# A change to a kernel

A Trainium2 kernel in Tile for eight cores. Each change is traced through the code before it is run; then its result is given, and at the end why.

## The inputs

From the reference program:

~~~python
kernel_name = 'mk_audio_tower_d1_tok_audfeat512_r4_936d05'
~~~

The reference program's inputs, by name, type and shape, before any split over the cores:

~~~text
x: bfloat16 [64, 32, 250]
L0_tok_W_ve: bfloat16 [128, 32]
L0_tok_b_ve: bfloat16 [128]
L0_tok_W_lin: bfloat16 [128, 128]
L0_tok_b_lin: bfloat16 [128]
L0_attn_w_qkv: bfloat16 [384, 128]
L0_attn_w_out: bfloat16 [128, 128]
L0_attn_b_out: bfloat16 [128]
L0_ffn_attn_w: bfloat16 [128, 1]
L0_ffn_attn_b: bfloat16 [1]
L0_ffn_gate_w: bfloat16 [128, 8]
L0_ffn_gate_b: bfloat16 [8]
L0_ffn_w1: bfloat16 [8, 128, 512]
L0_ffn_b1: bfloat16 [8, 512]
L0_ffn_w2: bfloat16 [8, 512, 128]
L0_ffn_b2: bfloat16 [8, 128]
~~~

## The kernel

This version passes the check below. Lines that stand in the diff are not repeated here, as marked.

~~~python
import math
from contextlib import ExitStack
import numpy as np
import ml_dtypes
import concourse.bass as bass
import concourse.tile as tile
from concourse import mybir
from concourse.libnrt import (
    PhysicalAddress,
    get_dma_mask_from_physical,
    logical_to_physical_core_id,
)
F32 = mybir.dt.float32
BF = mybir.dt.bfloat16
U32 = mybir.dt.uint32
ACTF = mybir.ActivationFunctionType
ALU = mybir.AluOpType
AX = mybir.AxisListType
T = 250
HT = 125
D = 128
NB = 8
NH = 8
NE = 8
ALPHA = 0.1
DECAY = -math.log(0.9)
EPS = 1e-5
def input_shard_spec():
    return {"x": (("core_a", "core_b", "hbm"), None, None)}
def _smoothing():
    a = np.zeros((T, T))
    a[0, 0] = 1.0
    for t in range(1, T):
        a[t] = (1 - ALPHA) * a[t - 1]
        a[t, t] += ALPHA
    m = 0.5 * (a + a[::-1, ::-1])
    d = np.zeros((T, T))
    for t in range(1, T):
        d[t, t] = 1.0
        d[t, t - 1] = -1.0
    return m @ d
def _consts():
    p = np.arange(128)
    eye = np.eye(128)
    cen = eye - 1.0 / 128
    mdt = _smoothing().T
    md = np.zeros((128, 2, T))
    md[:HT] = mdt.reshape(2, HT, T).transpose(1, 0, 2)
    diag = np.zeros((128, HT))
    k = np.arange(HT)
    diag[:HT] = np.exp(DECAY * np.maximum(k[:, None] - k[None, :], 0))
    q = np.arange(T)
    fq = np.zeros((128, T))
    fk = np.zeros((128, T))
    for j in range(4):
        r = 32 * j + 16
        fq[r] = 1.0
        fk[r] = np.where(q < HT, -q, 0)
        fq[r + 1] = (q >= HT)
# ... lines 60 to 70 stand in the diff
    PE, DVE, ACT, POOL, SP = nc.tensor, nc.vector, nc.scalar, nc.gpsimd, nc.sync
    out = outs[0]
    ca_np, cb_np = _consts()
    ca_d = nc.inline_tensor(ca_np, name="const_a")
    cb_d = nc.inline_tensor(cb_np, name="const_b")
    with ExitStack() as st:
        cp = st.enter_context(tc.sbuf_pool(name="consts", bufs=1))
        wk = st.enter_context(tc.sbuf_pool(name="work", bufs=2))
        ps_sc = st.enter_context(tc.psum_pool(name="ps_sc", bufs=2))
        ps_o = st.enter_context(tc.psum_pool(name="ps_o", bufs=1))
        ps_m = st.enter_context(tc.psum_pool(name="ps_m", bufs=3))
        def mt(shape, dt, name):
            return ps_m.tile(shape, dt, name=name, tag="m")
        nc.scalar.preload_act_table_set("exp_and_others")
        x_sb = cp.tile([128, 2, T], BF, name="x_sb")
        SP.dma_start(out=x_sb[:], in_=ins["x"][:, :, :].rearrange("(g b) c t -> (b c) g t", g=2))
        ca = cp.tile([128, 256 + 2 * T], BF, name="ca")
        ACT.dma_start(out=ca[:], in_=ca_d[:, :])
        ident = ca[:, 0:128]
        cen = ca[:, 128:256]
        mdt = ca[:, 256:].rearrange("p (c t) -> p c t", c=2)
        wlin = cp.tile([128, 128], BF, name="wlin")
        ACT.dma_start(out=wlin[:], in_=ins["L0_tok_W_lin"][:, :])
        wve = cp.tile([128, 32], BF, name="wve")
# ... lines 95 to 106 stand in the diff
            SP.dma_start(out=bcol[:, i:i + 1], in_=ins[nm][:].rearrange("(p o) -> p o", o=1))
        wout = cp.tile([128, 128], BF, name="wout")
        SP.dma_start(out=wout[:], in_=ins["L0_attn_w_out"][:, :])
        aw = cp.tile([128, 1], BF, name="aw")
        SP.dma_start(out=aw[:], in_=ins["L0_ffn_attn_w"][:, :])
        gw_b = cp.tile([128, NE], BF, name="gw_b")
        SP.dma_start(out=gw_b[:], in_=ins["L0_ffn_gate_w"][:, :])
        gb_b = cp.tile([128, NE], BF, name="gb_b")
        SP.dma_start(
            out=gb_b[:],
# ... lines 117 to 142 stand in the diff
        hbufs = []
        for i in range(NH_BUF):
            hb = cp.tile([128, 4, 256], BF, name=f"hbuf{i}")
            POOL.memset(hb[:, :, T:256], 0.0)
# ... lines 147 to 156 stand in the diff
        DVE.tensor_copy(wl[:], wl_ps[:])
        wve4 = cp.tile([128, 4, 32], BF, name="wve4")
        DVE.tensor_copy(wve4[:], wve[:].unsqueeze(1).to_broadcast([128, 4, 32]))
        w2_ps = mt([128, 256], F32, "w2_ps")
# ... lines 161 to 172 stand in the diff
                PE.matmul(
                    xs_ps[:, g, :], lhsT=xT[:, c, g, :], rhs=mdt[0:HT, c, :],
                    start=(g == 0 and c == 0), stop=(c == 1), skip_group_check=True,
# ... lines 176 to 193 stand in the diff
        PE.matmul(bt_ps[:, 1:2], lhsT=wl[:, 0:128], rhs=bcol[:, 0:1], start=False, stop=False, skip_group_check=True)
        PE.matmul(bt_ps[:, 1:2], lhsT=ident, rhs=bcol[:, 1:2], start=False, stop=False, skip_group_check=True)
        PE.matmul(bt_ps[:, 1:2], lhsT=ident, rhs=bcol[:, 2:3], start=False, stop=True, skip_group_check=True)
        btok = cp.tile([128, 2], BF, name="btok")
        DVE.tensor_copy(btok[:], bt_ps[:, 0:2])
        bc_ps = mt([128, 2], F32, "bc_ps")
# ... lines 200 to 221 stand in the diff
                    PE.matmul(
# ... lines 223 to 234 stand in the diff
                    PE.matmul(
                        rb_ps[:, i, c * HT:(c + 1) * HT],
# ... lines 237 to 250 stand in the diff
                b = 2 * p + i
                PE.matmul(
# ... lines 253 to 261 stand in the diff
            for g in range(2):
                PE.matmul(
# ... lines 264 to 270 stand in the diff
            )
            qp = qpads[b % NQ]
            for j in range(4):
                POOL.tensor_copy(qp[32 * j:32 * j + 32, :, j, :], q_sb[32 * j:32 * j + 32, :, :])
            k_ps = mt([128, 2, T], F32, "k_ps")
            for g in range(2):
                PE.matmul(
# ... lines 278 to 325 stand in the diff
            DVE.tensor_tensor(
# ... lines 327 to 335 stand in the diff
            r_ps = mt([128, 2, T], F32, "r_ps")
            for i in range(2):
                b = 2 * p + i
                PE.matmul(r_ps[:, i, :], lhsT=w2p[:, b % 4, 128:256], rhs=xs[:, b // 4, :],
# ... lines 340 to 364 stand in the diff
                    accum_out=pl[:, i:i + 1],
# ... lines 366 to 386 stand in the diff
                    )
                    SP.dma_start(
# ... lines 389 to 423 stand in the diff
            DVE.reciprocal(rden[:], den[:])
            if total is None:
                DVE.scalar_tensor_tensor(out=dst, in0=th[:], scalar=1.0, in1=rden[:], op0=ALU.add, op1=ALU.mult)
            else:
                DVE.scalar_tensor_tensor(out=dst, in0=th[:], scalar=1.0, in1=rden[:], op0=ALU.add, op1=ALU.mult,
                                         accum_out=total)
        def ffn_hidden(b, k):
# ... lines 431 to 443 stand in the diff
                    h_ps[:, :, 0:500].rearrange("p a (j t) -> p a j t", j=2), ACTF.Gelu,
                )
# ... lines 446 to 452 stand in the diff
                for c in range(4):
                    PE.matmul(
# ... lines 455 to 465 stand in the diff
                          start=(j == 0), stop=False, skip_group_check=True)
                PE.matmul(r_ps[:, j, :], lhsT=attnT[b][:, j::2], rhs=wo[:, 0:128],
# ... lines 468 to 481 stand in the diff
        R0 = [sum(RN[:r]) for r in range(len(RN))]
        o_sb = [cp.tile([HT, n, 256], BF, name=f"o_sb{r}") for r, n in enumerate(RN)]
        gath = [cp.tile([HT, 8, n, 256], BF, name=f"gath{r}") for r, n in enumerate(RN)]
        out_v = out[:, :, :].rearrange("(r b) (p j) o -> p r b (j o)", r=8, j=2)
        def round_of(b):
            return max(r for r in range(len(RN)) if R0[r] <= b)
# ... lines 488 to 497 stand in the diff
                        if task[0] <= 0:
                            try:
# ... lines 500 to 539 stand in the diff
            send(tc, cc, r, R0[r], n, o_sb, gath, out_v)
def send(tc, cc, r, b0, n, o_sb, gath, out_v):
    nc = tc.nc
    for arm in tc.SwitchCoreId([mybir.EngineType.Pool, mybir.EngineType.SP], n=256):
        rank = arm.logical % 8
        base = arm.logical - rank
        par = arm.node_id_4 & 1
        phys0 = logical_to_physical_core_id(base, par, trn_type="TRN2")
        if rank == 0:
            total = sum(
                bin(get_dma_mask_from_physical(logical_to_physical_core_id(base + k, par, trn_type="TRN2"), phys0)).count("1")
                for k in range(1, 8)
            )
            nc.sync.dma_start(out=out_v[:, 0, b0:b0 + n, :], in_=o_sb[r][:])
            cc.wait_entry_barrier(synchronizes=[g[:] for g in gath])
            cc.wait_inc(cc.sems[r], total, acquire=[gath[r][:]])
            for i in range(n):
                nc.sync.dma_start(out=out_v[:, 1:8, b0 + i, :], in_=gath[r][:, 1:8, i, :])
        else:
            me = int(arm) % 128
            pa = PhysicalAddress.from_phys(phys0)
            cc.remote_dma(
                gath[r][:, rank], o_sb[r][:], remote_sem=cc.sems[r], pid=pa.pnc, routing_id=pa.rid,
                dma_engine_mask=get_dma_mask_from_physical(me, phys0),
            )
~~~

## The check

Each version is built for the chip and then run in the instruction-level simulator with its race detector on. The run must end, and the outputs must be finite and agree with the reference within bounds. A version can fail by a data race, a semaphore race, a deadlock, NaN or inf, wrong values, a read of memory that it has not written, or a refusal by the build. The simulator fills memory that was never written with NaN and refuses most reads of bytes that still belong to an earlier tile. Tile gives a tile its slot at its first write; tiles of one tag take their slots in the order in which the code first writes them, while other ready work may be reordered; a deadlock over slots is found when the kernel is built. The race detector takes semaphore waits and drains, with what follows from them, as order. Queue order serves between TensorE's matmuls and transposes, except in the row-tile case below; on another engine it does not order a compute instruction's write after an earlier compute instruction's read, whatever the distance. It also counts as data races, when nothing orders them, two engines on one PSUM bank and 32-partition quadrant, reads included; two matmuls from different row tiles of one tiling mode into one bank and quadrant; and two Pool instructions in which different Q7 cores both read or both write the same 16 partitions, the cores being counted from each operand's start partition. A wait on an engine's compute instruction covers its earlier compute instructions. Most reads of SBUF or PSUM bytes last written under another tensor's name are refused, padding included.

## Change 1, to the kernel above

~~~diff
--- before.py
+++ after.py
@@ -60,11 +60,14 @@
         fk[r + 1] = np.where(q >= HT, -q, 0)
         fq[r + 2] = np.where(q < HT, -q, 0)
         fk[r + 2] = (q >= HT)
+        fk[r + 3] = 1.0
     row0 = np.zeros((128, T))
     row0[0] = 1.0
     oc = np.full((128, 2), 1.0 / 128)
+    dadd = np.zeros((128, HT))
+    dadd[:HT] = np.maximum(k[:, None] - k[None, :], 0)
     a = np.concatenate([eye, cen, md.reshape(128, 2 * T)], axis=1)
-    b = np.concatenate([diag, p[:, None], fq, fk, row0, oc], axis=1)
+    b = np.concatenate([diag, p[:, None], fq, fk, row0, oc, dadd], axis=1)
     return a.astype(ml_dtypes.bfloat16), b.astype(ml_dtypes.bfloat16)
 def kernel(tc, ins, outs):
     nc = tc.nc
@@ -95,12 +98,13 @@
         ACT.dma_start(out=wve[:], in_=ins["L0_tok_W_ve"][:, :])
         wqkv = cp.tile([128, 3, 128], BF, name="wqkv")
         SP.dma_start(out=wqkv[:], in_=ins["L0_attn_w_qkv"][:, :].rearrange("(i o) h -> o i h", i=3))
-        cb = cp.tile([128, 126 + 3 * T + 2], BF, name="cb")
+        cb = cp.tile([128, 126 + 3 * T + 2 + HT], BF, name="cb")
         SP.dma_start(out=cb[:], in_=cb_d[:, :])
         ediag = cb[0:HT, 0:HT]
         fq = cb[:, 126:126 + T]
         fk = cb[:, 126 + T:126 + 2 * T]
         row0 = cb[:, 126 + 2 * T:126 + 3 * T]
+        dadd = cb[0:HT, 126 + 3 * T + 2:]
         onec = cb[:, 126 + 3 * T:126 + 3 * T + 1]
         bcol = cp.tile([128, 3], BF, name="bcol")
         for i, nm in enumerate(["L0_tok_b_ve", "L0_tok_b_lin", "L0_attn_b_out"]):
@@ -117,26 +121,28 @@
             in_=ins["L0_ffn_gate_b"][:].rearrange("(o e) -> o e", o=1).to_broadcast([128, NE]),
         )
         w2p = cp.tile([128, 4, 256], BF, name="w2p")
-        DVE.memset(w2p[:], 0.0)
+        POOL.memset(w2p[:], 0.0)
         wq_p = cp.tile([128, 8, 32], BF, name="wq_p")
-        DVE.memset(wq_p[:], 0.0)
+        POOL.memset(wq_p[:], 0.0)
         wk_p = cp.tile([128, 8, 32], BF, name="wk_p")
-        DVE.memset(wk_p[:], 0.0)
+        POOL.memset(wk_p[:], 0.0)
         brow = cp.tile([128, 128], BF, name="brow")
-        DVE.memset(brow[:], 0.0)
+        POOL.memset(brow[:], 0.0)
         NQ = 3
         qpads, vaugs = [], []
         for i in range(NQ):
             qp = cp.tile([128, 2, 4, T], BF, name=f"qpad{i}")
-            DVE.memset(qp[:], 0.0)
+            POOL.memset(qp[:], 0.0)
             qpads.append(qp)
             va = cp.tile([HT, 2, NH, 17], BF, name=f"vaug{i}")
             DVE.memset(va[:], 1.0)
             vaugs.append(va)
+        mhalf = cp.tile([HT, 4], F32, name="mhalf")
+        DVE.memset(mhalf[:], -0.5)
         b1p = cp.tile([128, 512], BF, name="b1p")
-        POOL.memset(b1p[:], 0.0)
+        DVE.memset(b1p[:], 0.0)
         b2p = cp.tile([128, 128], BF, name="b2p")
-        POOL.memset(b2p[:], 0.0)
+        DVE.memset(b2p[:], 0.0)
         POOL.dma_start(out=b1p[0:NE, :], in_=ins["L0_ffn_b1"][:, :])
         POOL.dma_start(out=b2p[0:NE, :], in_=ins["L0_ffn_b2"][:, :])
         NH_BUF = 3
@@ -147,10 +153,12 @@
             hbufs.append(hb)
         w1s = [cp.tile([128, 512], BF, name=f"w1s{i}") for i in range(2 * NB)]
         w2s = [cp.tile([128, 4, 128], BF, name=f"w2s{i}") for i in range(2 * NB)]
-        iota = cp.tile([128, 1], F32, name="iota")
-        DVE.tensor_copy(iota[:], cb[:, 125:126])
-        fqb = cp.tile([128, NB, T], BF, name="fqb")
-        DVE.tensor_copy(fqb[:], fq.unsqueeze(1).to_broadcast([128, NB, T]))
+        xT_ps = mt([HT, 2, 2, 128], BF, "xT_ps")
+        for g in range(2):
+            for c in range(2):
+                PE.transpose(xT_ps[:, c, g, :], x_sb[:, g, c * HT:(c + 1) * HT], ident)
+        xT = cp.tile([HT, 2, 2, 128], BF, name="xT")
+        ACT.copy(xT[:], xT_ps[:])
         wl_ps = mt([128, 256], F32, "wl_ps")
         PE.matmul(wl_ps[:], lhsT=wlin[:], rhs=ca[:, 0:256], start=True, stop=True)
         wl = cp.tile([128, 256], BF, name="wl")
@@ -161,12 +169,6 @@
         PE.matmul(w2_ps[:], lhsT=wve4[:].rearrange("p a b -> p (a b)"), rhs=wl[:], start=True, stop=True)
         for s in range(4):
             DVE.tensor_copy(w2p[32 * s:32 * s + 32, s, :], w2_ps[32 * s:32 * s + 32, :])
-        xT_ps = mt([HT, 2, 2, 128], BF, "xT_ps")
-        for g in range(2):
-            for c in range(2):
-                PE.transpose(xT_ps[:, c, g, :], x_sb[:, g, c * HT:(c + 1) * HT], ident)
-        xT = cp.tile([HT, 2, 2, 128], BF, name="xT")
-        DVE.tensor_copy(xT[:], xT_ps[:])
         xs_ps = mt([128, 2, T], F32, "xs_ps")
         for g in range(2):
             for c in range(2):
@@ -176,18 +178,6 @@
                 )
         xs = cp.tile([128, 2, T], BF, name="xs")
         ACT.copy(xs[:], xs_ps[:])
-        for i, dst in enumerate([wq_p, wk_p]):
-            t_ps = mt([128, 128], F32, "wt_ps")
-            PE.matmul(t_ps[:], lhsT=wqkv[:, i, :], rhs=ident, start=True, stop=True)
-            DVE.tensor_copy(dst[:, :, 0:16], t_ps[:].rearrange("p (h d) -> p h d", h=8))
-        wv = cp.tile([128, 128], BF, name="wv")
-        t_ps = mt([128, 128], F32, "wt_ps")
-        PE.matmul(t_ps[:], lhsT=wqkv[:, 2, :], rhs=ident, start=True, stop=True)
-        DVE.tensor_copy(wv[:], t_ps[:])
-        wo_ps = mt([128, 256], F32, "wo_ps")
-        PE.matmul(wo_ps[:], lhsT=wout[:], rhs=ca[:, 0:256], start=True, stop=True)
-        wo = cp.tile([128, 256], BF, name="wo")
-        DVE.tensor_copy(wo[:], wo_ps[:])
         bt_ps = mt([128, 4], F32, "bt_ps")
         PE.matmul(bt_ps[:, 0:1], lhsT=wl[:, 0:128], rhs=bcol[:, 0:1], start=True, stop=False, skip_group_check=True)
         PE.matmul(bt_ps[:, 0:1], lhsT=ident, rhs=bcol[:, 1:2], start=False, stop=True, skip_group_check=True)
@@ -200,22 +190,40 @@
         PE.matmul(bc_ps[:], lhsT=cen, rhs=btok[:], start=True, stop=True)
         bc = cp.tile([128, 2], F32, name="bc")
         DVE.tensor_copy(bc[:], bc_ps[:])
-        br_ps = mt([1, 128], F32, "br_ps")
-        PE.matmul(br_ps[:], lhsT=btok[:, 1:2], rhs=ident, start=True, stop=True)
-        DVE.tensor_copy(brow[0:1, :], br_ps[:])
+        fqb = cp.tile([128, NB, T], BF, name="fqb")
+        def prep_qkv():
+            for i, dst in enumerate([wq_p, wk_p]):
+                t_ps = mt([128, 128], F32, "wt_ps")
+                PE.matmul(t_ps[:], lhsT=wqkv[:, i, :], rhs=ident, start=True, stop=True)
+                DVE.tensor_copy(dst[:, :, 0:16], t_ps[:].rearrange("p (h d) -> p h d", h=8))
+            t_ps = mt([128, 128], F32, "wt_ps")
+            PE.matmul(t_ps[:], lhsT=wqkv[:, 2, :], rhs=ident, start=True, stop=True)
+            DVE.tensor_copy(wv[:], t_ps[:])
+            DVE.tensor_copy(fqb[:], fq.unsqueeze(1).to_broadcast([128, NB, T]))
+        def prep_rest():
+            wo_ps = mt([128, 256], F32, "wo_ps")
+            PE.matmul(wo_ps[:], lhsT=wout[:], rhs=ca[:, 0:256], start=True, stop=True)
+            DVE.tensor_copy(wo[:], wo_ps[:])
+            br_ps = mt([1, 128], F32, "br_ps")
+            PE.matmul(br_ps[:], lhsT=btok[:, 1:2], rhs=ident, start=True, stop=True)
+            DVE.tensor_copy(brow[0:1, :], br_ps[:])
+            DVE.tensor_copy(awb[:], aw[:].to_broadcast([128, 128]))
+            DVE.tensor_copy(gw[:], gw_b[:])
+            DVE.tensor_copy(gb[:], gb_b[:])
+            DVE.tensor_copy(iota[:], cb[:, 125:126])
+        wv = cp.tile([128, 128], BF, name="wv")
+        wo = cp.tile([128, 256], BF, name="wo")
         awb = cp.tile([128, 128], BF, name="awb")
-        DVE.tensor_copy(awb[:], aw[:].to_broadcast([128, 128]))
         gw = cp.tile([128, NE], F32, name="gw")
-        DVE.tensor_copy(gw[:], gw_b[:])
         gb = cp.tile([128, NE], F32, name="gb")
-        DVE.tensor_copy(gb[:], gb_b[:])
-        mhalf = cp.tile([HT, 4], F32, name="mhalf")
-        POOL.memset(mhalf[:], -0.5)
-        def ln_center(src_ps, bias_col):
+        iota = cp.tile([128, 1], F32, name="iota")
+        def layernorm(src_ps, bias_col, dst):
             hc = wk.tile([128, 2, T], BF, name="hc", tag="hc", bufs=3)
             ACT.activation(hc[:], src_ps[:, :, :], ACTF.Identity, bias=bias_col)
+            yield 1
             sq = wk.tile([128, 2, T], BF, name="sq", tag="sq")
             POOL.tensor_tensor(out=sq[:], in0=hc[:], in1=hc[:], op=ALU.mult)
+            yield 2
             var_ps = mt([HT, 4], F32, "var_ps")
             for i in range(2):
                 for c in range(2):
@@ -223,12 +231,12 @@
                         var_ps[:, 2 * i + c:2 * i + c + 1], lhsT=sq[:, i, c * HT:(c + 1) * HT],
                         rhs=onec, start=(i == 0 and c == 0), stop=True, skip_group_check=True,
                     )
-            return hc, var_ps
-        def ln_scale(hc, var_ps, dst):
+            yield 1
             var = wk.tile([HT, 4], F32, name="var", tag="var")
             DVE.tensor_scalar(out=var[:], in0=var_ps[:], scalar1=EPS, scalar2=None, op0=ALU.add)
             rs = wk.tile([HT, 4], BF, name="rs", tag="rs")
             POOL.tensor_tensor(out=rs[:], in0=var[:], in1=mhalf[:], op=ALU.pow)
+            yield 2
             rb_ps = mt([128, 2, T], F32, "rb_ps")
             for i in range(2):
                 for c in range(2):
@@ -237,14 +245,15 @@
                         lhsT=rs[:, 2 * i + c:2 * i + c + 1].to_broadcast([HT, 128]),
                         rhs=ident[0:HT, 0:HT], start=(i == 0 and c == 0), stop=True, skip_group_check=True,
                     )
+            yield 1
             DVE.tensor_tensor(out=dst[:], in0=hc[:], in1=rb_ps[:, :, :], op=ALU.mult)
         n1 = [cp.tile([128, 2, T], BF, name=f"n1_{p}") for p in range(NB // 2)]
         n2 = [cp.tile([128, 2, T], BF, name=f"n2_{p}") for p in range(NB // 2)]
         attnT = [cp.tile([128, T], BF, name=f"attnT{b}") for b in range(NB)]
-        b1c = [cp.tile([128, 4], F32, name=f"b1c{b}") for b in range(NB)]
-        ohs = [cp.tile([128, 2], BF, name=f"oh{b}") for b in range(NB)]
-        gts = [cp.tile([128, 2], F32, name=f"g{b}") for b in range(NB)]
-        idxs = [cp.tile([128, 8], U32, name=f"idx{b}") for b in range(NB)]
+        oh = cp.tile([128, NB, 2], BF, name="oh")
+        b1c = cp.tile([128, 4, NB], F32, name="b1c")
+        gts = cp.tile([128, NB, 2], F32, name="gts")
+        idx = cp.tile([128, NB, 8], U32, name="idx")
         def stage_ln1(p):
             h_ps = mt([128, 2, T], F32, "h_ps")
             for i in range(2):
@@ -253,9 +262,9 @@
                     h_ps[:, i, :], lhsT=w2p[:, b % 4, 128:256], rhs=xs[:, b // 4, :],
                     start=(i == 0), stop=True, skip_group_check=True,
                 )
-            st1 = ln_center(h_ps, bc[:, 0:1])
-            yield 2
-            ln_scale(*st1, n1[p])
+            yield 1
+            yield from layernorm(h_ps, bc[:, 0:1], n1[p])
+        qkv = {}
         def stage_qkv(b):
             nT = n1[b // 2][:, b % 2, :]
             q_ps = mt([128, 2, T], F32, "q_ps")
@@ -264,7 +273,8 @@
                     q_ps[:, g, :], lhsT=wq_p[:, 4 * g:4 * g + 4, :].rearrange("p a b -> p (a b)"), rhs=nT,
                     start=(g == 0), stop=True, skip_group_check=True,
                 )
-            q_sb = wk.tile([128, 2, T], BF, name="q_sb", tag="q_sb", bufs=3)
+            yield 1
+            q_sb = wk.tile([128, 2, T], BF, name="q_sb", tag="q_sb")
             DVE.scalar_tensor_tensor(
                 out=q_sb[:], in0=q_ps[:], scalar=1.0 / (4.0 * DECAY),
                 in1=fqb[:, b, :].unsqueeze(1).to_broadcast([128, 2, T]), op0=ALU.mult, op1=ALU.add,
@@ -278,48 +288,75 @@
                     k_ps[:, g, :], lhsT=wk_p[:, 4 * g:4 * g + 4, :].rearrange("p a b -> p (a b)"), rhs=nT,
                     start=(g == 0), stop=True, skip_group_check=True,
                 )
+            yield 1
             k_sb = wk.tile([128, 2, T], BF, name="k_sb", tag="k_sb", bufs=3)
             DVE.tensor_tensor(
                 out=k_sb[:], in0=k_ps[:], in1=fk.unsqueeze(1).to_broadcast([128, 2, T]), op=ALU.add
             )
+            va = vaugs[b % NQ]
+            qkv[b] = (qp, k_sb, va)
             v_ps = mt([HT, 2, 128], F32, "v_ps")
             for c in range(2):
                 PE.matmul(
                     v_ps[:, c, :], lhsT=nT[:, c * HT:(c + 1) * HT], rhs=wv[:],
                     start=(c == 0), stop=True, skip_group_check=True,
                 )
-            va = vaugs[b % NQ]
+            yield 1
             DVE.tensor_copy(va[:, :, :, 0:16], v_ps[:].rearrange("p c (h d) -> p c h d", h=8))
-            return qp, k_sb, va
-        def stage_attn(b, qp, k_sb, va):
-            po = ps_o.tile([128, 2, NH, 17], F32, name="po", tag="po")
-            for c in range(2):
-                for g in range(2):
-                    if c or g:
-                        yield
-                    sc = ps_sc.tile([128, 2, 512], F32, name="sc", tag="sc")
-                    for jj in range(2):
-                        PE.matmul(
-                            sc[0:HT, jj, 0:500], lhsT=k_sb[:, g, c * HT:(c + 1) * HT],
-                            rhs=qp[:, g, 2 * jj:2 * jj + 2, :].rearrange("p a t -> p (a t)"),
-                            start=True, stop=True,
-                        )
-                    pt = wk.tile([HT, 4, T], BF, name="pt", tag="pt", bufs=3)
-                    ACT.activation(
-                        pt[:].rearrange("p (a j) t -> p a (j t)", a=2), sc[0:HT, :, 0:500], ACTF.Exp, scale=DECAY
+        tiles = {}
+        outs_ps = {}
+        def score(t):
+            b, c, g = t // 4, t // 2 % 2, t % 2
+            qp, k_sb, _ = qkv[b]
+            sc = ps_sc.tile([128, 2, 512], F32, name="sc", tag="sc")
+            for jj in range(2):
+                PE.matmul(
+                    sc[0:HT, jj, 0:500], lhsT=k_sb[:, g, c * HT:(c + 1) * HT],
+                    rhs=qp[:, g, 2 * jj:2 * jj + 2, :].rearrange("p a t -> p (a t)"),
+                    start=True, stop=not diag_on_pe(t), skip_group_check=True,
+                )
+            if diag_on_pe(t):
+                for jj in range(2):
+                    PE.matmul(
+                        sc[0:HT, jj, 0:500].rearrange("p (a t) -> p a t", a=2)[:, :, c * HT:(c + 1) * HT],
+                        lhsT=ident[0:HT, 0:HT], rhs=dadd.unsqueeze(1).to_broadcast([HT, 2, HT]),
+                        start=False, stop=True, skip_group_check=True,
                     )
-                    DVE.tensor_tensor(
-                        out=pt[:, :, c * HT:(c + 1) * HT], in0=pt[:, :, c * HT:(c + 1) * HT],
-                        in1=ediag.unsqueeze(1).to_broadcast([HT, 4, HT]), op=ALU.mult,
+            tiles[t] = sc
+        def diag_on_pe(t):
+            return t // 2 % 2 == 1
+        def expo(t):
+            sc = tiles[t]
+            pt = wk.tile([HT, 4, T], BF, name="pt", tag="pt", bufs=5)
+            ACT.activation(
+                pt[:].rearrange("p (a j) t -> p a (j t)", a=2), sc[0:HT, :, 0:500], ACTF.Exp, scale=DECAY
+            )
+            tiles[t] = pt
+        def diag(t):
+            if diag_on_pe(t):
+                return
+            c = t // 2 % 2
+            pt = tiles[t]
+            DVE.tensor_tensor(
+                out=pt[:, :, c * HT:(c + 1) * HT], in0=pt[:, :, c * HT:(c + 1) * HT],
+                in1=ediag.unsqueeze(1).to_broadcast([HT, 4, HT]), op=ALU.mult,
+            )
+        def pv(t):
+            b, c, g = t // 4, t // 2 % 2, t % 2
+            va = qkv[b][2]
+            if t % 4 == 0:
+                outs_ps[b] = ps_o.tile([128, 2, NH, 17], F32, name="po", tag="po")
+            po, pt = outs_ps[b], tiles.pop(t)
+            for j in range(4):
+                h = 4 * g + j
+                for qc in range(2):
+                    PE.matmul(
+                        po[:, qc, h, :], lhsT=pt[:, j, 122 * qc:122 * qc + 128], rhs=va[:, c, h, :],
+                        start=(c == 0 and g == 0 and j == 0 and qc == 0), stop=(c == 1),
+                        skip_group_check=True,
                     )
-                    for j in range(4):
-                        h = 4 * g + j
-                        for qc in range(2):
-                            PE.matmul(
-                                po[:, qc, h, :], lhsT=pt[:, j, 122 * qc:122 * qc + 128], rhs=va[:, c, h, :],
-                                start=(c == 0 and g == 0 and j == 0 and qc == 0), stop=(c == 1),
-                                skip_group_check=True,
-                            )
+        def attn_out(b):
+            po = outs_ps.pop(b)
             rec = wk.tile([128, 2, NH], F32, name="rec", tag="rec")
             DVE.reciprocal(rec[:], po[:, :, :, 16])
             a_sb = wk.tile([128, 2, NH, 16], BF, name="a_sb", tag="a_sb")
@@ -327,9 +364,11 @@
                 out=a_sb[:], in0=po[:, :, :, 0:16], in1=rec[:].unsqueeze(3).to_broadcast([128, 2, NH, 16]),
                 op=ALU.mult,
             )
+            yield 1
             at_ps = mt([128, 2, 128], BF, "at_ps")
             for qc in range(2):
                 PE.transpose(at_ps[:, qc, :], a_sb[:, qc].rearrange("p h d -> p (h d)"), ident)
+            yield 1
             DVE.tensor_copy(attnT[b][:, 0:HT], at_ps[:, 0, 0:HT])
             DVE.tensor_copy(attnT[b][:, HT:T], at_ps[:, 1, 3:128])
         def stage_post(p, late):
@@ -340,25 +379,31 @@
                           start=(i == 0), stop=False, skip_group_check=True)
                 PE.matmul(r_ps[:, i, :], lhsT=wo[:, 128:256], rhs=attnT[b][:],
                           start=False, stop=True, skip_group_check=True)
-            st2 = ln_center(r_ps, bc[:, 1:2])
-            yield 2
-            ln_scale(*st2, n2[p])
+            yield 1
+            yield from layernorm(r_ps, bc[:, 1:2], n2[p])
+            yield 1
             s_ps = mt([128, 2, T], F32, "s_ps")
             PE.matmul(s_ps[:].rearrange("p a t -> p (a t)"), lhsT=awb[:],
                       rhs=n2[p][:].rearrange("p a t -> p (a t)"), start=True, stop=True)
+            yield 1
             mx_s = wk.tile([128, 2], F32, name="mx_s", tag="mx_s")
             DVE.tensor_reduce(out=mx_s[:], in_=s_ps[:], axis=AX.X, op=ALU.max)
             nm = wk.tile([128, 2], F32, name="nm", tag="nm")
             DVE.tensor_scalar(out=nm[:], in0=mx_s[:], scalar1=-0.5 if late else -1.0, scalar2=None, op0=ALU.mult)
-            yield 2
+            yield 1
             ee = wk.tile([128, 2, T], F32, name="ee", tag="ee")
             se = wk.tile([128, 2], F32, name="se", tag="se")
+            ths = []
+            for i in range(2):
+                if late:
+                    ths.append(half_tanh(s_ps[:, i, :], nm[:, i:i + 1], T))
+                else:
+                    ACT.activation(ee[:, i, :], s_ps[:, i, :], ACTF.Exp, bias=nm[:, i:i + 1], accum_out=se[:, i:i + 1])
+            yield 1
             pl = wk.tile([128, 2], F32, name="pl", tag="pl")
             for i in range(2):
                 if late:
-                    exp_by_tanh(ee[:, i, :], s_ps[:, i, :], nm[:, i:i + 1], se[:, i:i + 1], T)
-                else:
-                    ACT.activation(ee[:, i, :], s_ps[:, i, :], ACTF.Exp, bias=nm[:, i:i + 1], accum_out=se[:, i:i + 1])
+                    exp_of_tanh(ee[:, i, :], ths[i], se[:, i:i + 1], T)
                 junk = wk.tile([128, T], F32, name="junk", tag="junk")
                 DVE.scalar_tensor_tensor(
                     out=junk[:], in0=n2[p][:, i, :], scalar=1.0, in1=ee[:, i, :], op0=ALU.mult, op1=ALU.mult,
@@ -366,21 +411,24 @@
                 )
             rse = wk.tile([128, 2], F32, name="rse", tag="rse")
             DVE.reciprocal(rse[:], se[:])
-            pn = wk.tile([128, 2], F32, name="pn", tag="pn")
-            DVE.tensor_tensor(out=pn[:], in0=pl[:], in1=rse[:], op=ALU.mult)
-            lg_ps = mt([128, 2, NE], F32, "lg_ps")
-            for i in range(2):
-                PE.matmul(lg_ps[:, i, :], lhsT=pn[:, i:i + 1].to_broadcast([128, 128]), rhs=gw[:],
+            DVE.tensor_tensor(out=pn[:, 2 * p:2 * p + 2], in0=pl[:], in1=rse[:], op=ALU.mult)
+        pn = cp.tile([128, NB], F32, name="pn")
+        def stage_gate(bs):
+            n, b0 = len(bs), bs[0]
+            lg_ps = mt([128, n, NE], F32, "lg_ps")
+            for i, b in enumerate(bs):
+                PE.matmul(lg_ps[:, i, :], lhsT=pn[:, b:b + 1].to_broadcast([128, 128]), rhs=gw[:],
                           start=(i == 0), stop=True, skip_group_check=True)
-            lg = wk.tile([128, 2, NE], F32, name="lg", tag="lg")
-            DVE.tensor_tensor(out=lg[:], in0=lg_ps[:], in1=gb[:].unsqueeze(1).to_broadcast([128, 2, NE]), op=ALU.add)
-            mx = wk.tile([128, 2, 8], F32, name="mx", tag="mx")
-            for i in range(2):
-                b = 2 * p + i
+            yield 1
+            lg = wk.tile([128, n, NE], F32, name="lg", tag=f"lg{n}")
+            DVE.tensor_tensor(out=lg[:], in0=lg_ps[:], in1=gb[:].unsqueeze(1).to_broadcast([128, n, NE]), op=ALU.add)
+            mx = wk.tile([128, n, 8], F32, name="mx", tag=f"mx{n}")
+            for i, b in enumerate(bs):
                 DVE.max(mx[:, i, :], lg[:, i, :])
-                DVE.max_index(idxs[b][:], mx[:, i, :], lg[:, i, :])
+            for i, b in enumerate(bs):
+                DVE.max_index(idx[:, b, :], mx[:, i, :], lg[:, i, :])
                 for k in range(2):
-                    e = SP.value_load(idxs[b][0:1, k:k + 1], min_val=0, max_val=NE - 1)
+                    e = SP.value_load(idx[0:1, b, k:k + 1], min_val=0, max_val=NE - 1)
                     SP.dma_start(
                         out=w1s[2 * b + k][:],
                         in_=ins["L0_ffn_w1"][bass.ds(e, 1), :, :].rearrange("e d h -> d (e h)"),
@@ -389,35 +437,40 @@
                         out=w2s[2 * b + k][:],
                         in_=ins["L0_ffn_w2"][bass.ds(e, 1), :, :].rearrange("e (p c) o -> p (e c) o", c=4),
                     )
-                idf = wk.tile([128, 2], F32, name="idf", tag="idf")
-                DVE.tensor_copy(idf[:], idxs[b][:, 0:2])
-                DVE.tensor_scalar(out=ohs[b][:], in0=idf[:], scalar1=iota[:], scalar2=None, op0=ALU.is_equal)
-                bs_ps = mt([128, 4], F32, "bs_ps")
-                for c in range(4):
-                    PE.matmul(bs_ps[:, c:c + 1], lhsT=b1p[:, c::4], rhs=ohs[b][:, 1:2],
-                              start=(c == 0), stop=True, skip_group_check=True)
-                DVE.tensor_copy(b1c[b][:], bs_ps[:])
-            df = wk.tile([128, 2, 8], F32, name="df", tag="df")
-            DVE.tensor_tensor(out=df[:], in0=mx[:], in1=mx[:, :, 0:1].to_broadcast([128, 2, 8]), op=ALU.subtract)
-            yield 2
-            ex = wk.tile([128, 2, 8], F32, name="ex", tag="ex")
-            exp_by_tanh(ex[:].rearrange("p a e -> p (a e)"), df[:].rearrange("p a e -> p (a e)"), None, None, 16)
-            z = wk.tile([128, 2], F32, name="z", tag="z")
+            df = wk.tile([128, n * 8], F32, name="df", tag=f"df{n}")
+            DVE.tensor_tensor(out=df[:].rearrange("p (a e) -> p a e", a=n), in0=mx[:],
+                              in1=mx[:, :, 0:1].to_broadcast([128, n, 8]), op=ALU.subtract)
+            idf = wk.tile([128, n, 2], F32, name="idf", tag=f"idf{n}")
+            DVE.tensor_copy(idf[:], idx[:, b0:b0 + n, 0:2])
+            DVE.tensor_scalar(out=oh[:, b0:b0 + n, :], in0=idf[:], scalar1=iota[:], scalar2=None, op0=ALU.is_equal)
+            yield 1
+            th = half_tanh(df[:], None, n * 8)
+            bs_ps = mt([128, 4, n], F32, "bs_ps")
+            for c in range(4):
+                PE.matmul(bs_ps[:, c, :], lhsT=b1p[:, c::4], rhs=oh[:, b0:b0 + n, 1],
+                          start=(c == 0), stop=True, skip_group_check=True)
+            yield 1
+            DVE.tensor_copy(b1c[:, :, b0:b0 + n], bs_ps[:])
+            ex = wk.tile([128, n, 8], F32, name="ex", tag=f"ex{n}")
+            exp_of_tanh(ex[:].rearrange("p a e -> p (a e)"), th, None, n * 8)
+            z = wk.tile([128, n], F32, name="z", tag=f"z{n}")
             DVE.tensor_reduce(out=z[:], in_=ex[:], axis=AX.X, op=ALU.add)
-            z2 = wk.tile([128, 2], F32, name="z2", tag="z2")
+            z2 = wk.tile([128, n], F32, name="z2", tag=f"z2{n}")
             DVE.tensor_tensor(out=z2[:], in0=ex[:, :, 0], in1=ex[:, :, 1], op=ALU.add)
-            z3 = wk.tile([128, 2], F32, name="z3", tag="z3")
+            z3 = wk.tile([128, n], F32, name="z3", tag=f"z3{n}")
             DVE.scalar_tensor_tensor(out=z3[:], in0=z[:], scalar=1e-9, in1=z2[:], op0=ALU.mult, op1=ALU.add)
-            rz = wk.tile([128, 2], F32, name="rz", tag="rz")
+            rz = wk.tile([128, n], F32, name="rz", tag=f"rz{n}")
             DVE.reciprocal(rz[:], z3[:])
-            for i in range(2):
-                DVE.tensor_scalar(out=gts[2 * p + i][:], in0=ex[:, i, 0:2], scalar1=rz[:, i:i + 1], scalar2=None, op0=ALU.mult)
-        def exp_by_tanh(dst, src, half_bias, total, n):
+            DVE.tensor_tensor(out=gts[:, b0:b0 + n, :], in0=ex[:, :, 0:2],
+                              in1=rz[:].unsqueeze(2).to_broadcast([128, n, 2]), op=ALU.mult)
+        def half_tanh(src, half_bias, n):
             th = wk.tile([128, n], F32, name="th", tag=f"th{n}")
             if half_bias is None:
                 ACT.activation(th[:], src, ACTF.Tanh, scale=0.5)
             else:
                 ACT.activation(th[:], src, ACTF.Tanh, scale=0.5, bias=half_bias)
+            return th
+        def exp_of_tanh(dst, th, total, n):
             den = wk.tile([128, n], F32, name="den", tag=f"den{n}")
             DVE.tensor_scalar(out=den[:], in0=th[:], scalar1=-1.0, scalar2=1.0, op0=ALU.mult, op1=ALU.add)
             rden = wk.tile([128, n], F32, name="rden", tag=f"rden{n}")
@@ -431,13 +484,15 @@
             nT = n2[b // 2][:, b % 2, :]
             w1k = w1s[2 * b + k]
             h_ps = ps_sc.tile([128, 2, 512], F32, name="h_ps", tag="sc")
-            h_sb = hbufs[(2 * b + k) % NH_BUF]
             for c in range(4):
                 o = h_ps[:, c // 2, (c % 2) * T:(c % 2) * T + T]
                 PE.matmul(o, lhsT=w1k[:, c::4], rhs=nT, start=(c % 2 == 0), stop=(k == 1), skip_group_check=True)
                 if k == 0:
-                    PE.matmul(o, lhsT=b1p[:, c::4], rhs=ohs[b][:, 0:1].to_broadcast([128, T]),
+                    PE.matmul(o, lhsT=b1p[:, c::4], rhs=oh[:, b, 0:1].to_broadcast([128, T]),
                               start=False, stop=True, skip_group_check=True)
+            return h_ps
+        def ffn_gelu(b, k, h_ps):
+            h_sb = hbufs[(2 * b + k) % NH_BUF]
             if k == 0:
                 ACT.activation(
                     h_sb[:, :, 0:T].rearrange("p (a j) t -> p a j t", a=2),
@@ -446,7 +501,7 @@
             else:
                 for c in range(4):
                     ACT.activation(h_sb[:, c, 0:T], h_ps[:, c // 2, (c % 2) * T:(c % 2) * T + T], ACTF.Gelu,
-                                   bias=b1c[b][:, c:c + 1])
+                                   bias=b1c[:, c, b:b + 1])
             return h_sb
         def ffn_out(b, k, h_sb, y_ps):
             for j in range(2):
@@ -455,11 +510,9 @@
                         y_ps[:, k, j, :], lhsT=h_sb[:, c, j::2], rhs=w2s[2 * b + k][:, c, :],
                         start=(k == 0 and c == 0 and j == 0), stop=False, skip_group_check=True,
                     )
-                PE.matmul(y_ps[:, k, j, :], lhsT=ohs[b][:, k:k + 1].to_broadcast([128, 128]), rhs=b2p[:],
+                PE.matmul(y_ps[:, k, j, :], lhsT=oh[:, b, k:k + 1].to_broadcast([128, 128]), rhs=b2p[:],
                           start=False, stop=True, skip_group_check=True)
-        def ffn_combine(b, y_ps):
-            eo = wk.tile([HT, 2, 256], BF, name="eo", tag="eo")
-            ACT.activation(eo[:], y_ps[0:HT].rearrange("p k j o -> p k (j o)"), ACTF.Gelu)
+        def ffn_residual(b):
             r_ps = mt([HT, 2, 128], F32, "r1_ps")
             for j in range(2):
                 PE.matmul(r_ps[:, j, :], lhsT=xs[:, b // 4, j::2], rhs=w2p[:, b % 4, 0:128],
@@ -468,14 +521,20 @@
                           start=False, stop=False, skip_group_check=True)
                 PE.matmul(r_ps[:, j, :], lhsT=row0[:, 0:HT], rhs=brow[:],
                           start=False, stop=True, skip_group_check=True)
+            return r_ps
+        def ffn_gelu_out(y_ps):
+            eo = wk.tile([HT, 2, 256], BF, name="eo", tag="eo")
+            ACT.activation(eo[:], y_ps[0:HT].rearrange("p k j o -> p k (j o)"), ACTF.Gelu)
+            return eo
+        def ffn_combine(b, eo, r_ps):
             acc = wk.tile([HT, 256], F32, name="acc", tag="acc")
             DVE.scalar_tensor_tensor(
-                out=acc[:], in0=eo[:, 0, :], scalar=gts[b][0:HT, 0:1], in1=r_ps[:].rearrange("p j o -> p (j o)"),
+                out=acc[:], in0=eo[:, 0, :], scalar=gts[0:HT, b, 0:1], in1=r_ps[:].rearrange("p j o -> p (j o)"),
                 op0=ALU.mult, op1=ALU.add,
             )
             r = round_of(b)
             DVE.scalar_tensor_tensor(
-                out=o_sb[r][:, b - R0[r], :], in0=eo[:, 1, :], scalar=gts[b][0:HT, 1:2], in1=acc[:],
+                out=o_sb[r][:, b - R0[r], :], in0=eo[:, 1, :], scalar=gts[0:HT, b, 1:2], in1=acc[:],
                 op0=ALU.mult, op1=ALU.add,
             )
         RN = [2, 2, 2, 1, 1]
@@ -488,10 +547,11 @@
         with tc.collective(
             replica_groups=[list(range(8))], shared_outs=[g[:] for g in gath], sems=len(RN)
         ) as cc:
-            with tc.manual_schedule(engines={mybir.EngineType.Activation}):
+            E = mybir.EngineType
+            with tc.manual_schedule(engines={E.Activation, E.PE, E.DVE, E.Pool}):
                 side = []
-                def start(gen):
-                    side.append([0, gen])
+                def start(gen, delay=0):
+                    side.append([delay, gen])
                 def tick():
                     for task in list(side):
                         task[0] -= 1
@@ -500,40 +560,75 @@
                                 task[0] = next(task[1])
                             except StopIteration:
                                 side.remove(task)
-                for _ in stage_ln1(0):
-                    pass
-                qkv = {0: stage_qkv(0)}
-                start(stage_ln1(1))
-                for b in range(NB):
-                    att = stage_attn(b, *qkv.pop(b))
-                    for t in range(4):
-                        if b == 0 and t == 1:
-                            qkv[1] = stage_qkv(1)
-                        if t == 0 and b % 2 == 1 and b // 2 + 2 < NB // 2:
-                            start(stage_ln1(b // 2 + 2))
-                        if t == 1 and b % 2 == 0 and b > 0:
-                            start(stage_post(b // 2 - 1, False))
-                        tick()
-                        next(att, None)
-                        if t == 3 and b + 2 < NB:
-                            qkv[b + 2] = stage_qkv(b + 2)
-                while side:
+                def drain(gen):
+                    for _ in gen:
+                        pass
+                def gate_after(p, late, bs):
+                    yield from stage_post(p, late)
+                    if bs:
+                        yield 1
+                        yield from stage_gate(bs)
+                ln0, ln1 = stage_ln1(0), stage_ln1(1)
+                next(ln0)
+                next(ln0)
+                prep_qkv()
+                next(ln1)
+                while next(ln0, None):
+                    next(ln1)
+                start(ln1)
+                drain(stage_qkv(0))
+                NT = 4 * NB
+                POST_AT = {8 * p + 9: p for p in range(NB // 2)}
+                score(0)
+                t = 0
+                while t < NT + 2:
+                    if t == 0:
+                        start(stage_qkv(1))
+                    if t == 1:
+                        prep_rest()
+                    if t in (0, 8):
+                        start(stage_ln1(2 if t == 0 else 3))
+                    if t % 4 == 3 and t // 4 + 2 < NB:
+                        start(stage_qkv(t // 4 + 2))
+                    if t + 1 < NT:
+                        score(t + 1)
+                    if t < NT:
+                        expo(t)
+                    if t >= 6 and (t - 6) % 4 == 0:
+                        start(attn_out((t - 6) // 4))
+                    if t in POST_AT:
+                        p = POST_AT[t]
+                        start(gate_after(p, p >= 2, {1: [0, 1, 2, 3], 2: [4, 5]}.get(p)))
                     tick()
-                pend = None
-                for b in range(NB):
-                    y_ps = mt([128, 2, 2, 128], F32, "y_ps")
-                    for k in range(2):
-                        if b == 0 and k == 1:
-                            start(stage_post(NB // 2 - 1, True))
-                        tick()
-                        h_sb = ffn_hidden(b, k)
-                        ffn_out(b, k, h_sb, y_ps)
-                        if k == 0 and pend is not None:
-                            ffn_combine(*pend)
-                            finish_batch(tc, cc, pend[0], RN, R0, o_sb, gath, out_v)
-                    pend = (b, y_ps)
-                ffn_combine(*pend)
-                finish_batch(tc, cc, pend[0], RN, R0, o_sb, gath, out_v)
+                    if 0 <= t - 1 < NT:
+                        diag(t - 1)
+                    if 0 <= t - 2 < NT:
+                        pv(t - 2)
+                    t += 1
+                start(attn_out(NB - 1))
+                units = [(b, k) for b in range(NB) for k in range(2)]
+                ys, hps, hsb, eos, res = {}, {}, {}, {}, {}
+                for u in range(len(units) + 4):
+                    if u == 2:
+                        start(gate_after(3, True, [6, 7]))
+                    if u < len(units):
+                        hps[u] = ffn_hidden(*units[u])
+                    if 0 <= u - 1 < len(units):
+                        hsb[u - 1] = ffn_gelu(*units[u - 1], hps.pop(u - 1))
+                    if u >= 4 and u % 2 == 0 and (u - 4) // 2 < NB:
+                        b = (u - 4) // 2
+                        eos[b] = ffn_gelu_out(ys.pop(b))
+                        res[b] = ffn_residual(b)
+                    if 0 <= u - 2 < len(units):
+                        b, k = units[u - 2]
+                        if k == 0:
+                            ys[b] = mt([128, 2, 2, 128], F32, "y_ps")
+                        ffn_out(b, k, hsb.pop(u - 2), ys[b])
+                    tick()
+                    if u >= 4 and u % 2 == 0 and (u - 4) // 2 < NB:
+                        b = (u - 4) // 2
+                        ffn_combine(b, eos.pop(b), res.pop(b))
+                        finish_batch(tc, cc, b, RN, R0, o_sb, gath, out_v)
 def finish_batch(tc, cc, b, RN, R0, o_sb, gath, out_v):
     for r, n in enumerate(RN):
         if b == R0[r] + n - 1:
~~~

### Trace

1. Hunks in order.
- `_consts`: row `fk[r + 3] = 1.0`; a new `dadd` of [128, 125]; `b` gains 125 columns.
- `cb`: width 878 to 1003, with `dadd` as its tail slice.
- Memsets: `w2p`, `wq_p`, `wk_p`, `brow`, `qpad*` move to Pool; `mhalf`, `b1p`, `b2p` move to DVE.
- `xT_ps`/`xT` move earlier, and the copy goes to ACT. `prep_qkv` and `prep_rest` collect weight preparation.
- `layernorm` becomes one generator. `oh`, `b1c`, `gts`, `idx` become single tiles over all batches.
- `stage_qkv` gains yields; tag `q_sb` has 2 slots instead of 3.
- `stage_attn` is split into `score`, `expo`, `diag`, `pv`, `attn_out`; tag `pt` has 5 slots.
- `stage_post` loses its gating to `stage_gate`; `exp_by_tanh` is split; the FFN is split.
- The manual schedule now holds Activation, PE, DVE and Pool, with a new driver loop and `POST_AT`.

2. Constants. The columns of `b` are 125 + 1 + 750 + 2 + 125 = 1003, and `cb` is 126 + 750 + 2 + 125 = 1003. `dadd` starts at 878, behind `oc` at 876..877. Does `fk[r + 3] = 1.0` change the scores? Its partner is row r+3 of q. That row is 0 from the zero columns 16..31 of `wq_p`, and no printed line sets `fq[r + 3]`, though the `fq` loop is shown through r+2. Product 0; closed.

3. Diagonal on PE. For c = 1, `exp(DECAY * (s + max(k-q,0)))` equals the old `exp(DECAY*s) * ediag`. Integers up to 124 are exact in bf16. Each jj has its own 2 KiB bank. The first matmul there has `start=True` over columns 0..499, so its bits are set and the `start=False` matmul adds, as the Trainium skill's page on PSUM states. The shapes [125, 2, 125] agree on both sides. `diag(t)` returns for these t, so nothing is applied twice.

4. Pool memset of `qp`, then Pool `tensor_copy(qp[32 * j:32 * j + 32, ...])`. Do different Q7 cores write the same 16 partitions unordered? For j = 1, core 0 of the copy writes partitions 32..47, which core 2 of the memset wrote. The Trainium skill's GPSIMD page says that program order is no barrier between cores. The copy, however, waits for `q_sb`, which follows from q_ps, n1, rb_ps, rs, var and var_ps, and var_ps waits for the Pool instruction that wrote `sq`. In code order `sq` comes behind the memset, and a wait on an engine's compute instruction covers its earlier compute instructions. Ordered through that chain, provided that the memsets keep their place ahead of `sq`.

5. Prologue. `next(ln0)` twice gives h_ps and hc. `prep_qkv` fills wq_p, wk_p, wv and fqb. `next(ln1)` issues its h_ps. The while loop yields 2, 1, 2, 1 and then ends with n1[0] written. `drain(stage_qkv(0))` reads n1[0] afterwards. Order is good.

6. QKV timing. `start(stage_qkv(1))` at t=0: q at tick 0, k matmul at 1, `qkv[1]` set at 2, va at 3. `score(4)` is called at t=3, after it. For b=2, started at t=3: q at 3, k at 4, set at 5, va at 6; `score(8)` is at t=7 and `pv(8)` at t=10. Later batches repeat by 4. Buffers with three copies: b=3 writes qpad0 at t=8, behind batch 0's last score (called at t=2), and vaug0 at t=10, behind `pv(3)` at t=5. Closed.

7. `po` has one slot. `pv(4)` first writes the new one at t=6. `start(attn_out(0))` is also at t=6, and its first step runs in `tick()`, ahead of `pv(4)`: `DVE.reciprocal(rec[:], po[:, :, :, 16])` and the multiply both read the old `po`. The slot can then be released. Closed.

8. When is attnT[b] written? `if t >= 6 and (t - 6) % 4 == 0: start(attn_out((t - 6) // 4))`. attn_out has two yields of 1: it reads po at t = 4b+6, transposes at 4b+7, and `DVE.tensor_copy(attnT[b][:, 0:HT], ...)` comes at 4b+8. So attnT[0] is written at t=8, attnT[1] at t=12, attnT[6] at t=32, and attnT[7] only after the loop through `start(attn_out(NB - 1))`.

9. When is attnT read? `POST_AT = {8 * p + 9: p for p in range(NB // 2)}` gives 9, 17, 25, 33. At t=9, `start(gate_after(0, ...))` has delay 0, so the same iteration's `tick()` lowers it to -1 and calls `next`. Does anything delay the matmul? `gate_after` begins with `yield from stage_post(p, late)`. `stage_post` begins with `r_ps = mt(...)`, the loop over i, and the matmuls; its first printed yield stands behind them. For i=1, b=1: `PE.matmul(r_ps[:, i, :], lhsT=wo[:, 128:256], rhs=attnT[b][:], ...)` reads attnT[1] at t=9. Even `pv(7)`, the last contribution to batch 1, is only issued later in that iteration, and the copy into attnT[1] comes at t=12.

10. Could another writer have filled attnT[1]? `attnT = [cp.tile([128, T], BF, name=f"attnT{b}") ...]` is one tile per batch with no memset in the printed code, and attn_out's two copies are its only printed writers. Could the scheduler move the read behind the write? Dependencies follow code order: the read comes first, so the later write is a write after read, not a producer. PE is also held to manual order.

11. The middle and last trips repeat it. p=1 at t=17 reads attnT[3], written at t=20. p=2 at t=25 reads attnT[5], written at t=28. p=3 at t=33 lies inside `while t < NT + 2` (t up to 33) and reads attnT[7] before its write; a second `gate_after(3, True, [6, 7])` at u == 2 then redoes p=3.

12. Remaining places, briefly. In `stage_gate`, `bs_ps` [128, 4, n] matches `b1c[:, :, b0:b0 + n]`, `oh` and `gts` are written over the slices that the FFN reads, and `idx` over those that `stage_gate` itself reads. PSUM stays at 4 + 1 + 3 = 8 banks.

13. Weighing. The fault met first is the read of attnT[1] at t=9, four passes before any consistent time for it, on every schedule. The bytes have no writer ahead of the read, so the forecast is a read of memory never written. NaN travelling on through r_ps is the same fault seen later, and a build stop on a tile without a slot is a lesser possibility.

Verdict before the run: it reads memory that it has not written, or goes out of bounds (chance of passing: 3 in 100).

### Result

The version read memory that it had not written, or went out of bounds.

~~~text
concourse.bass_interp.WorkerFailure: Worker process crashed during simulation: 1 (exit code 1), 2 (exit code 1), 3 (exit code 1), 4 (exit code 1), 5 (exit code 1), 6 (exit code 1), 7 (exit code 1), 8 (exit code 1)
Worker 1 raised RuntimeError: Attempt to read data for sbuf tensor attnT1_254 (id: 87) accessed memory that's uninitialized
(The other workers' errors are in this exception's `raised`, and on stderr.)
~~~

## Trying a fix

Steps 8, 9 and 11 hold: attnT1_254 is attnT[1], read at t=9 and written at t=12. Since `POST_AT` must here be 8p+12 or later, the gates' `oh` copies end in ticks 34, 42 and 50, behind `ffn_hidden`'s reads, so drains are added before u=0 and u=12.

~~~diff
--- before.py
+++ after.py
@@ -579,5 +579,5 @@
                 drain(stage_qkv(0))
                 NT = 4 * NB
-                POST_AT = {8 * p + 9: p for p in range(NB // 2)}
+                POST_AT = {8 * p + 12: p for p in range(NB // 2)}
                 score(0)
                 t = 0
@@ -610,4 +610,7 @@
                 ys, hps, hsb, eos, res = {}, {}, {}, {}, {}
                 for u in range(len(units) + 4):
+                    if u in (0, 12):
+                        while side:
+                            tick()
                     if u == 2:
                         start(gate_after(3, True, [6, 7]))
~~~

At 12, 20 and 28 `attn_out` stands earlier in `side`, so its copy precedes the post matmul; p=3 runs only from u=2. The drains finish `oh`, `w1s`, `b1c` and `gts` before batches 0 and 6. Recounted tiles of tag `m` reach 3 across ticks, beyond the already built prologue's 4. The rearranged order may still expose a slot deadlock or a Pool race that the early crash hid. Chance of passing: 66 in 100.

The patched version passed the check.

The run confirms the two edits together in the simulator, not on a chip; neither was tested alone. They cure the fault but give up overlap: about 11 side ticks run before u=0, 7 before u=12. "end in ticks 34, 42 and 50" blames `POST_AT` for all three; 50 comes from `if u == 2`, and that gate was already too late in the failing version. The p=3 entry of `POST_AT`, now 36, is dead and could be dropped.

## Why change 1 failed

A tile's read takes as producer only a writer that stands ahead of it in code order, so in a driver of generators the order of the steps decides. Before the change, four `next(att, None)` calls finished a batch's attention within its own pass. `stage_post` for each of the first three pairs started in the next even batch, and that of the last pair in the FFN loop, in each case after both `attnT` tiles were written.

A second fault lay behind the first; no run reports it, and it is counted from the printed code. `stage_gate` writes `oh` 14 ticks after the first step of its post. Started at `u == 2`, the gate of batches 6 and 7 reaches that step at u = 16, while `ffn_hidden(6, 0)` is called at u = 12. Moving `POST_AT` to `8 * p + 12` alone would have made the other gates late too. The drains put every gate ahead of its readers.

A chip would be harmed too (not run): for p = 0 to 2 nothing redoes the post, so stale bytes for the odd batch would enter `r_ps` and go on into n2 and the gating.

The trace in hindsight. The forecast was right. Steps 8 to 10 decided it. The later trips of step 11 recount correctly, though no run reached a report on them.

Step 13 is false where it says "four passes before any consistent time for it". At t = 12, `attn_out(1)` stands earlier in `side` than a post started in that pass, so its copies precede the read. The gap is three passes, and the patched version, which starts the post there, passed.

Step 12 compared the slices of `oh`, `gts` and `idx` but not when they are written, and so missed that the gate of batches 6 and 7 comes after `ffn_hidden` at u = 12.

The result settles step 13's doubt about "a build stop on a tile without a slot": simulation was reached. Step 4 rested on a proviso about the place of the Pool memsets; the patched version keeps those lines and passed in the simulator.

To carry over. When a kernel is rewritten as generators stepped by a shared tick, tabulate for each tile the pass of its write and of its read, including which task comes first within a tick. Check the second batch of a pair, since the first may already be written, and recount every later reader once a start is moved.
